# A change to a kernel

A Trainium2 kernel in raw Bass. Each change is traced through the code before it is run; then its result is given, and at the end why.

## The inputs

From the reference program:

~~~python
kernel_name = 'mk_hybrid_d1_jaxref_r8_64d692'
~~~

The reference program's inputs, by name, type and shape:

~~~text
L0_attn_a_x: float32 [16, 256, 128]
L0_attn_a_wq: float32 [128, 128]
L0_attn_a_bq: float32 [128]
L0_attn_a_wk: float32 [128, 128]
L0_attn_a_bk: float32 [128]
L0_attn_a_wv: float32 [128, 128]
L0_attn_a_bv: float32 [128]
L0_attn_a_wo: float32 [128, 128]
L0_attn_a_bo: float32 [128]
L0_attn_b_W_qkv: float32 [128, 384]
L0_attn_b_b_qkv: float32 [384]
L0_attn_b_W_proj: float32 [128, 128]
L0_attn_b_b_proj: float32 [128]
L0_ffn_Wr: float32 [128, 8]
L0_ffn_Wg: float32 [8, 128, 512]
L0_ffn_Wu: float32 [8, 128, 512]
L0_ffn_Wd: float32 [8, 512, 128]
~~~

## The kernel

This version passes the check below. Parts that the changes do not touch are left out, as marked.

~~~python
import math
import struct
from contextlib import ExitStack
import concourse.bass as bass
from concourse import mybir
F32 = mybir.dt.float32
BF16 = mybir.dt.bfloat16
I32 = mybir.dt.int32
ALU = mybir.AluOpType
ACT = mybir.ActivationFunctionType
AX_X = mybir.AxisListType.X
P = 128
B, T, D = 16, 256, 128
H, HD = 16, 8
NBLK = B * T // P
TERMS = 6
ROWS = TERMS * HD
E, HID = 8, 512
HB = HID // P
G = 2
HALF = NBLK // 2
SIZE = (16, 16)
BASE = (0, SIZE[0])
QUADS = (SIZE[0] // 4, SIZE[1] // 4)
TILES = 2 * NBLK + E - 1
OWN = 2 * SIZE[0] + E - 1
EARLY = 2 * SIZE[0] - E + 1
MIXED = OWN - EARLY
CST_DESC, CST_TILE, CST_HEAD, CST_TRIU = 0, E, E + TILES, E + TILES + P
# ... lines 30 to 35 left out
POS = [8 * (h // 8) + 4 * (h % 2) + (h % 8) // 2 for h in range(H)]
RING = 3
RSQRT_MAGIC = float(0x5F3759DF)
def blocks(n):
    return NBLK * (n // G) + BASE[n % G]
def quads(n):
    return blocks(n) // 4
def after(eng, sem, value):
    if isinstance(value, int) and value <= 0:
        return
    eng.wait_ge(sem, value)
class Layer:
    pass
def build(nc, A, out):
    with ExitStack() as ctx:
# ... lines 51 to 63 left out
        x = sb("x", [P, NBLK, D])
        cst = sb("cst", [P, CST_COLS])
        mean_rstd = sb("mean_rstd", [P, NBLK, 2])
        bn6 = sb("bn6", [P, NBLK, 6])
        nwt = sb("nwt", [P, 3, NBLK])
# ... lines 69 to 71 left out
        ones_row = sb("ones_row", [1, T])
# ... lines 73 to 79 left out
        vp = [sb(f"vp{r}", [P, 2, H, 32]) for r in range(RING)]
# ... lines 81 to 85 left out
        rden = sb("rden", [P, H])
# ... lines 87 to 90 left out
        junk = sb("junk", [P, 3, T])
        st = sb("st", [P, 4])
        row = sb("row", [1, 56])
        prow = sb("prow", [1, 8, H])
        half = sb("half", [1, 2, H])
        scb = [sb(f"scb{r}", [P, 2, H]) for r in range(RING)]
        neg_shift = [sb(f"neg_shift{r}", [8, 2]) for r in range(RING)]
        wg = sb("wg", [P, E * HID])
        wu = sb("wu", [P, E * HID])
        wd = sb("wd", [P, E * HID])
        wr = sb("wr", [P, E])
        xn = sb("xn", [P, NBLK, D])
        pT_rows = pT[:].rearrange("p a (b c) -> p (a b) c", c=D)
        def gathered(g, pair):
            return pT_rows[:, pair, :] if g == 0 else xn[:, pair, :]
# ... lines 106 to 109 left out
        lg = sb("lg", [P, SIZE[0], E])
        ea = sb("ea", [P, SIZE[0], E])
        eb = sb("eb", [P, SIZE[0], E])
        pick = [sb(f"pick{i}", [P, SIZE[0], E]) for i in range(2)]
        pickb = sb("pickb", [P, SIZE[0], E], BF16)
        counts = sb("counts", [P, 2, SIZE[0], E])
        v12 = sb("v12", [P, 3, SIZE[0]])
        e1 = sb("e1", [P, SIZE[0]])
        slotf = sb("slotf", [P, 2, SIZE[0]])
        slot = [sb(f"slot{g}", [P, 2, SIZE[g]], I32) for g in range(G)]
        wgt = [sb(f"wgt{g}", [P, 2, SIZE[g]]) for g in range(G)]
# ... lines 121 to 127 left out
        cmpt = sb("cmpt", [1, max(OWN, TILES - EARLY), E])
        tef = sb("tef", [1, TILES])
        tem = sb("tem", [1, TILES])
        te = sb("te", [1, TILES], I32)
        xin = [sb(f"xin{i}", [P, D]) for i in range(2)]
        xTt = [sb(f"xTt{i}", [P, P]) for i in range(2)]
        sg = [sb(f"sg{i}", [P, HID]) for i in range(2)]
        wgc = [sb(f"wgc{i}", [P, HID]) for i in range(2)]
        wuc = [sb(f"wuc{i}", [P, HID]) for i in range(2)]
        hT = [sb(f"hT{i}", [P, HB, P]) for i in range(2)]
        ysb = [sb(f"ysb{i}", [P, D]) for i in range(2)]
        xg = dram("xg", (TILES * P, D))
        eo = dram("eo", (TILES * P, D))
# ... lines 141 to 150 left out
        s_chain = sem("s_chain")
# ... lines 152 to 160 left out
        r_sem = {n: sem("R_" + n) for n in ["xn", "T_ps", "T", "lg_ps", "lg", "d12", "e12", "pickb", "cnt_ps", "cnt",
                                            "slots", "x"]}
        r_scat = [sem(f"R_scat{g}") for g in range(G)]
        r_gat = [sem(f"R_gat{q}") for q in range(NBLK // 4)]
        f_sem = {n: sem("F_" + n) for n in ["T_ps", "xT", "wg", "wu", "g", "u", "silu", "h", "y_ps", "y"]}
# ... lines 166 to 172 left out
        SEMS = ["w", "w_vo", "wp", "bcol_ps", "bcol", "xs", "xT_ps", "xT", "qk_ps", "qk", "split", "scr_w", "stack",
                "S", "mx", "mxu", "mT", "m1", "m2", "mscr", "mrow", "ST", "exp", "pT", "PV", "oT", "tO_ps",
                "rden", "on", "onT_ps", "onT", "y", "x1", "v_ps", "v",
# ... lines 176 to 189 left out
        LA = layer("A", True)
        LB = layer("B", False)
        LB.s["pT"] = LB.s["exp"]
        def kcols(L):
            return 384 if L.causal else 512
        def pe_setup(pe, L):
# ... lines 196 to 198 left out
            for o in range(2):
                last = nc.tensor.matmul(psM[:, o:o + 1], L.b_perm[0:1, o, :], ones_row[0:1, 0:1],
# ... lines 201 to 236 left out
        def pe_step(pe, L, j, c, P_, V_, S_, T_, O_):
# ... lines 238 to 259 left out
            def out_transposes(qb):
                for q in range(4):
                    last = nc.tensor.transpose(psN[:, q * P:(q + 1) * P], oT[:, q, qb * P:(qb + 1) * P], ident[:])
                last.then_inc(s["tO_ps"], 1)
# ... lines 264 to 274 left out
            for h in range(H):
# ... lines 276 to 291 left out
                if S_:
                    if h == 0:
                        after(pe, s["stack"], 64 * (bS + 1))
                    after(pe, s["mx"], 16 * bS + h - 1)
                    last_s = scores(0)
                if T_:
                    if h % 8 == 0:
                        after(pe, s["mrow"], 32 * (2 * bT + h // 8 + 1))
                    after(pe, s["exp"], 16 * bT + h - 1)
# ... lines 301 to 314 left out
                if h == 1:
                    if T_:
                        after(pe, s["mxu"] if L.causal else s["mx"], (2 if L.causal else 16) * (bT + 1))
                        after(pe, s["x1"], 2 * bO)
# ... lines 319 to 321 left out
                if h == 1 and S_ and not L.causal:
                    after(pe, s["pool"], PCH * (j - 1))
                    after(pe, s["v"], bS)
                    after(pe, s["row"], 4 * j if P_ else 4 * min(j, B))
                    nc.tensor.matmul(psM[:, 0:2 * H], ones_row[0:1, 0:P],
                                     prow[0:1, 0:2, :].rearrange("p a h -> p (a h)"),
                                     start=True, stop=True, skip_group_check=True)
                    for u in range(2):
                        last = nc.tensor.matmul(psM[0:8, 2 * H + u:2 * H + u + 1],
                                                prow[0:1, 2, 8 * u:8 * u + 8], ones_row[0:1, 0:1],
# ... lines 332 to 337 left out
                if h == 12 and V_:
# ... lines 339 to 343 left out
                    else:
                        after(pe, s["qk"], 2 * B)
# ... lines 346 to 354 left out
                if h == 4 and O_:
# ... lines 356 to 358 left out
                    else:
                        after(pe, s["x1"], 2 * bO)
# ... lines 361 to 365 left out
                if h == 9 and S_:
                    after(pe, s["mxu"] if L.causal else s["mx"], 2 * bS + 1 if L.causal else 16 * bS + 8)
                    after(pe, s["qk"], 2 * (j + 1) if P_ else 2 * B)
# ... lines 369 to 372 left out
                if h == 11 and O_:
                    after(pe, s["x1"], 2 * bO + 1)
# ... lines 375 to 381 left out
        def act_setup(act, L):
            act.wait_ge(L.s["bcol_ps"], 1)
            nc.scalar.activation(L.b_col[:], psM[:, 0:2], ACT.Copy).then_inc(L.s["bcol"], 1)
            act.wait_ge(L.s["bcol"], 1)
        def act_xT(act, L, j):
            after(act, L.s["xT_ps"], j + 1)
            after(act, L.s["v_ps"], j - 2)
            nc.scalar.activation(xT[j % 3][:], psM[:, 0:T], ACT.Copy).then_inc(L.s["xT"], 1)
# ... lines 390 to 401 left out
        def act_sum(act, L, j, i):
# ... lines 403 to 408 left out
            nc.scalar.activation(junk[:, i - 1, :], src, ACT.Square if i == 1 else ACT.Abs,
                                 accum_out=st[:, i:i + 1]).then_inc(s["col"], 1)
        def act_step(act, L, j, c, P_, V_, S_, T_, O_):
# ... lines 412 to 415 left out
            def split_copy(i):
# ... lines 417 to 420 left out
                nc.scalar.activation(part[:, :, i, :], src[:], ACT.Copy).then_inc(s["split"], 1)
            def high_max(b, u, ring):
                after(act, s["mT"], 2 * b + u + 1)
                after(act, s["mscr"], 16 * (2 * b + u))
                if L.causal:
                    nc.scalar.activation(mrow[0:8, 0, :], (psM, psN)[u][0:8, 0:T], ACT.Copy).then_inc(s["m1"], 1)
# ... lines 427 to 430 left out
            def evac_oT(b, half):
                after(act, s["PV"], 4 * b + 2 * half + 2)
                after(act, s["tO_ps"], 2 * b)
                nc.scalar.activation(oT[:, 2 * half:2 * half + 2, :], psO[half][:].rearrange("p (a t) -> p a t", a=2),
                                     ACT.Copy).then_inc(s["oT"], 1)
            def evac_onT(qb):
                after(act, s["onT_ps"], 2 * bO + qb + 1)
                after(act, s["y"], 2 * bO + qb)
                nc.scalar.activation(onT[:], psN[:, 0:P], ACT.Copy).then_inc(s["onT"], 1)
            for h in range(H):
# ... lines 441 to 456 left out
                if T_:
# ... lines 458 to 460 left out
                    if L.causal:
                        nc.scalar.activation(pT[:, g % 8, 0:cols], psT[g % 2][:, 0:cols], ACT.Exp,
                                             scale=float(HD) ** -0.5).then_inc(s["exp"], 1)
                    else:
                        i = POS[g]
                        r = (c - 3) % 3
                        nc.scalar.activation(pT[:, g % 8, 0:cols], psT[g % 2][:, 0:cols], ACT.Exp,
                                             scale=scb[r][:, 0, i:i + 1],
                                             bias=scb[r][:, 1, i:i + 1]).then_inc(s["exp"], 1)
# ... lines 470 to 485 left out
        def dve_xs(dve, L, j):
            after(dve, L.s["xT_ps"], j)
            for k in range(2):
                blk = 2 * j + k
                ins = nc.vector.tensor_scalar(xs[:, k, :].unsqueeze(1), x[:, bass.ds(blk, 1), :],
                                              mean_rstd[:, bass.ds(blk, 1), 0:1].rearrange("p a b -> p (a b)"),
                                              mean_rstd[:, bass.ds(blk, 1), 1:2].rearrange("p a b -> p (a b)"),
# ... lines 493 to 519 left out
        def dve_step(dve, L, j, c, P_, V_, S_, T_, O_):
# ... lines 521 to 523 left out
            C_ = not L.causal and 0 <= j - 1 < B
# ... lines 525 to 536 left out
            def normalise(qb):
                after(dve, s["tO_ps"], 2 * bO + qb + 1)
# ... lines 539 to 542 left out
                nc.vector.tensor_tensor(out=on[:].rearrange("p (h c) -> p h c", c=HD), in0=o4[:, :, 0:HD],
                                        in1=rden[:].unsqueeze(2).to_broadcast([P, H, HD]),
                                        op=ALU.mult).then_inc(s["on"], 1)
            def residual(qb):
                after(dve, s["y"], 2 * bO + qb + 1)
                after(dve, s["xb"], bO + 1)
                blk = x[:, bass.ds(2 * bO + qb, 1), :]
                nc.vector.tensor_tensor(out=blk, in0=blk, in1=psN[:, P:2 * P].unsqueeze(1),
                                        op=ALU.add).then_inc(s["x1"], 1)
            for h in range(H):
                if L.causal and ((h == 8 and S_) or (h == 0 and T_)):
                    b, u = (bS, 0) if h == 8 else (bT, 1)
                    after(dve, s["mx"], 16 * b + 8 * u + 8)
# ... lines 556 to 558 left out
                if S_:
# ... lines 560 to 568 left out
                    nc.vector.tensor_reduce(mx3[:, u, 0:n, pos:pos + 1].rearrange("p a b -> p (a b)"),
                                            psS[h % 2][:, 0:kcols(L)].rearrange("p (a k) -> p a k", a=n),
                                            AX_X, ALU.max).then_inc(s["mx"], 1)
# ... lines 572 to 581 left out
                if h == 1 and S_ and not L.causal:
                    r = (c - 2) % 3
                    after(dve, s["bc_ps"], j - 1)
                    after(dve, s["exp"], 16 * (j - 5) + 16)
                    nc.vector.tensor_copy(scb[r][:].rearrange("p a h -> p (a h)"),
                                          psM[:, 0:2 * H]).then_inc(s["bc"], 1)
                    nc.vector.tensor_copy(neg_shift[r][:], psM[0:8, 2 * H:2 * H + 2]).then_inc(s["bc"], 1)
# ... lines 589 to 617 left out
        def pool_chain(pool, L, b):
# ... lines 619 to 621 left out
            inf_x = row[0:1, 48:49].to_broadcast([1, H])
# ... lines 623 to 651 left out
        def pool_step(pool, L, j, c, P_, V_, S_, T_, O_):
# ... lines 653 to 666 left out
            if not L.causal and 0 <= j - 1 < B:
# ... lines 668 to 672 left out
            if not L.causal:
                L.pool_hook(pool, j, H)
            if L.causal and T_:
                for h in range(H):
                    after(pool, s["exp"], 16 * bT + h + 1)
# ... lines 678 to 708 left out
        def sp_step(sp, L, j, c, P_, V_, S_, T_, O_):
# ... lines 710 to 722 left out
            stack = 0 <= j - 1 < B
# ... lines 724 to 737 left out
        def pipeline(step, eng, L, first=0):
            def flags(j):
                return [0 <= j < B] + [0 <= j - d < B for d in (2, 2, 3, 4)]
            for j in range(first, B + 4):
# ... lines 742 to 764 left out
        def tiles_done(p, l, count):
            return 16 * (l * ((TILES + 1 - p) // 2) + (count + 1 - p) // 2)
        def ffn_over(eng, l):
            eng.wait_ge(f_sem["y"], TILES * (l + 1))
            for i in range(2):
                eng.wait_ge(f_st[i], tiles_done(i, l, TILES))
        def layer_over(eng, L):
            s = L.s
            for name, count in (("x1", 2 * B), ("y", 2 * B), ("exp", 16 * B), ("PV", 4 * B), ("oT", 2 * B),
                                ("onT", 2 * B), ("stack", 64 * B), ("mrow", 64 * B), ("v", B), ("split", 4 * B),
                                ("pT", 16 * B)):
                eng.wait_ge(s[name], count)
# ... lines 777 to 781 left out
        AHEAD = TILES - 10
# ... lines 783 to 788 left out
        ROUTE_LN, ROUTE_T, ROUTE_LG, ROUTE_PICK, ROUTE_CNT, ROUTE_SUM, ROUTE_BASE, ROUTE_SLOT = 0, 1, 2, 3, 4, 5, 6, 7
        POOL_COPIES = ROUTE_SLOT + 2
# ... lines 791 to 804 left out
        def dve_tokens(dve, n, lo, hi):
            for k in range(lo, hi):
                nc.vector.tensor_scalar(xn[:, k, :], x[:, k, :], mean_rstd[:, k, 0:1], mean_rstd[:, k, 1:2],
                                        ALU.subtract, ALU.mult).then_inc(r_sem["xn"], 1)
        def pe_tokens(pe, n, i):
            g, r = n % G, r_sem
# ... lines 811 to 817 left out
        def pe_logits(pe, n, i):
            r = r_sem
# ... lines 820 to 825 left out
        def pe_counts(pe, n):
            r, w = r_sem, SIZE[n % G] * E
# ... lines 828 to 832 left out
        def pe_route(pe, l, k):
            n, free = 2 * l + 1, l * TILES + k + 1
            if k in (ROUTE_T, ROUTE_LG, ROUTE_CNT):
                pe.wait_ge(f_sem["xT"], free)
            if k == ROUTE_T:
                pe_tokens(pe, n, QUADS[1] - 1)
            if k == ROUTE_LG:
                pe_logits(pe, n, QUADS[1] - 1)
            if k == ROUTE_CNT:
                pe_counts(pe, n)
            for b in range(2 if l == 0 else 0):
                if k in (AHEAD_XT[b], AHEAD_QK[b], AHEAD_QSUM[b], AHEAD_ROWS[b]):
                    pe.wait_ge(f_sem["xT"], min(free, (l + 1) * TILES))
                if k == AHEAD_XT[b]:
                    pe_xT(pe, LB, b)
                if k == AHEAD_QK[b]:
                    pe_qk(pe, LB, b)
                if k == AHEAD_QSUM[b]:
                    pe_qsum(pe, LB, b)
                if k == AHEAD_ROWS[b]:
                    pe_rows(pe, LB, b)
        def act_tokens(act, n, i):
            r = r_sem
            act.wait_ge(r["T_ps"], quads(n) + i + 1)
            after(act, r["lg_ps"], quads(n) + max(i - 3, 0))
            nc.scalar.activation(xnT[i % 4][:], psM[:], ACT.Copy).then_inc(r["T"], 1)
        def act_weights(act, n):
            r = r_sem
            act.wait_ge(r["d12"], n + 1)
            size = SIZE[n % G]
            nc.scalar.activation(e1[:, 0:size], v12[:, 2, 0:size], ACT.Exp).then_inc(r["e12"], 1)
# ... lines 864 to 871 stand in the diff
                if k == AHEAD_QK[b]:
                    act_sum(act, LB, b, 3)
                    act_qk(act, LB, b, 0)
                    act_qk(act, LB, b, 1)
                if k == AHEAD_ABS[b]:
                    act_abs(act, LB, b)
                    act_sum(act, LB, b, 1)
                if k == AHEAD_QSUM[b]:
                    act_sum(act, LB, b, 2)
        def dve_counts(dve, n):
            r = r_sem
            dve.wait_ge(r["cnt_ps"], n + 1)
            size = SIZE[n % G]
            nc.vector.tensor_copy(counts[:, :, 0:size, :],
                                  psM[:, 0:2 * size * E].rearrange("p (a k e) -> p a k e", a=2, e=E)).then_inc(r["cnt"], 1)
            dve.wait_ge(r["cnt"], n + 1)
        def dve_logits(dve, n, lo, hi, count):
            r = r_sem
            dve.wait_ge(r["lg_ps"], quads(n) + hi)
            c0, c1 = 4 * E * lo, 4 * E * hi
            nc.vector.tensor_copy(lg[:].rearrange("p k e -> p (k e)")[:, c0:c1],
                                  logit_bank(n, hi - 1)[:, c0:c1]).then_inc(r["lg"], 1)
            dve.wait_ge(r["lg"], count)
        def dve_route(dve, l, k):
            n = 2 * l + 1
            late = NBLK - 4 - BASE[1]
            if k == ROUTE_LN:
                dve_ln_stats(dve, NBLK - 4, NBLK, s_ln[n])
                dve.wait_ge(s_ln[n], 2)
                dve_tokens(dve, n, NBLK - 4, NBLK)
            if k == ROUTE_LG:
                dve_logits(dve, n, QUADS[1] - 1, QUADS[1], LG_COPIES[n] + 2)
            if k == ROUTE_PICK:
                dve_pick(dve, n, 0, late, SIZE[1])
                dve_pick(dve, n, 1, late, SIZE[1])
# ... lines 907 to 913 stand in the diff
                dve_route_part(dve, n, 4)
                dve_route_part(dve, n, 5)
            if k == ROUTE_SLOT:
                dve_route_part(dve, n, 6)
            if k == ROUTE_SLOT + 1:
                dve_route_part(dve, n, 7)
            if k == ROUTE_SLOT + 2:
                dve_route_part(dve, n, 8)
            for b in range(2 if l == 0 else 0):
                if k == AHEAD_QSUM[b]:
                    dve_qmax(dve, LB, b)
                if k == AHEAD_ROWS[b]:
                    dve_rows(dve, LB, b)
            if l == 0 and k == AHEAD_ROWS[0] + 2:
                dve_seed(dve, LB, 0)
        def dve_pick(dve, n, i, lo, hi):
            shape = [P, hi - lo, E]
            desc = cst[:, CST_DESC:CST_DESC + E].unsqueeze(1).to_broadcast(shape)
            lgs, ea_, pick_ = (t[:, lo:hi, :] for t in (lg, ea, pick[i]))
            v, last = v12[:, i, lo:hi], slotf[:, 0, lo:hi]
            link(nc.vector.tensor_reduce(v, lgs, AX_X, ALU.max))
            link(nc.vector.tensor_tensor(out=ea_, in0=lgs, in1=v.unsqueeze(2).to_broadcast(shape), op=ALU.is_equal))
            link(nc.vector.tensor_tensor(out=ea_, in0=ea_, in1=desc, op=ALU.mult))
            link(nc.vector.tensor_reduce(last, ea_, AX_X, ALU.max))
# ... lines 938 to 942 left out
        def dve_picked(dve, n):
            size = SIZE[n % G]
            nc.vector.tensor_tensor(out=pickb[:, 0:size, :], in0=pick[0][:, 0:size, :], in1=pick[1][:, 0:size, :],
                                    op=ALU.add).then_inc(r_sem["pickb"], 1)
            nc.vector.tensor_tensor(out=v12[:, 2, 0:size], in0=v12[:, 1, 0:size], in1=v12[:, 0, 0:size],
                                    op=ALU.subtract).then_inc(r_sem["d12"], 1)
        def dve_route_part(dve, n, stage):
            g = n % G
            r = r_sem
            size = SIZE[g]
# ... lines 953 to 1026 left out
            if stage == 7:
# ... lines 1028 to 1030 left out
                nc.vector.tensor_copy(slot[g][:], sf).then_inc(r["slots"], 1)
# ... lines 1032 to 1037 left out
            if stage == 8 and g == 0:
# ... lines 1039 to 1043 left out
                link(nc.vector.tensor_scalar(tef[:, 0:EARLY], tef[:, 0:EARLY], float(E - 1), float(HID),
                                             ALU.min, ALU.mult))
                nc.vector.tensor_copy(te[:, 0:EARLY], tef[:, 0:EARLY]).then_inc(r["slots"], 1)
            if stage == 8 and g == 1:
                passed(2, EARLY, TILES)
# ... lines 1049 to 1054 left out
                link(nc.vector.tensor_scalar(late, late, float(E - 1), float(HID), ALU.min, ALU.mult))
                nc.vector.tensor_copy(te[:, EARLY:], late).then_inc(r["slots"], 1)
        def pool_scatter(pool, n, pair):
            g, k, i = n % G, pair // 2, pair % 2
            if pair == 0:
                pool.wait_ge(r_sem["slots"], 2 * n + 1)
            nc.gpsimd.indirect_dma_start(
                xg, bass.IndirectOffsetOnAxis(ap=slot[g][:, i, k:k + 1], axis=0),
                xn[:, BASE[g] + k, :], None).then_inc(r_scat[g], 16)
        def pool_gather(pool, n, pair):
            g, k, i = n % G, pair // 2, pair % 2
            if pair == 0:
                for p in range(2):
                    pool.wait_ge(f_st[p], tiles_done(p, n // G, (OWN, TILES)[g]))
            if pair == (2 * HALF, 0)[g]:
                for q in range(G):
                    pool.wait_ge(r_scat[q], 16 * 2 * SIZE[q] * (n // G + 1))
            nc.gpsimd.indirect_dma_start(
                gathered(g, pair), None, eo[0:(OWN, TILES)[g] * P, :],
                bass.IndirectOffsetOnAxis(ap=slot[g][:, i, k:k + 1], axis=0)
                ).then_inc(r_gat[(BASE[g] + k) // 4], 16)
        def pool_ffn(pool, l):
            n0 = l * TILES
            pool.wait_ge(r_sem["slots"], 4 * l + 2)
            for t in range(POOL_COPIES):
                e = expert(pool, l, t)
# ... lines 1081 to 1087 stand in the diff
                pool_gather(pool, 2 * l, pair)
            if l == 0:
                pool_xb(pool, LB, 0)
                pool_split(pool, LB, 0)
                pool_xb(pool, LB, 1)
                pool_chain(pool, LB, 0)
                pool_split(pool, LB, 1)
        def dve_add_expert(g, k, i):
            blk = x[:, BASE[g] + k, :]
            nc.vector.scalar_tensor_tensor(out=blk, in0=gathered(g, 2 * k + i), scalar=wgt[g][:, i, k:k + 1],
                                           in1=blk, op0=ALU.mult, op1=ALU.add).then_inc(r_sem["x"], 1)
        def dve_combine_0(dve, l, k):
            if k % 4 == 0:
                dve.wait_ge(r_gat[k // 4], 16 * 8 * (l + 1))
            dve_add_expert(0, k, 0)
            dve.wait_ge(r_sem["x"], 2 * (NBLK * l + k) + 1)
            dve_add_expert(0, k, 1)
        def dve_combine_1(dve, l, q):
            dve.wait_ge(r_gat[QUADS[0] + q], 16 * 8 * (l + 1))
            for i in range(2):
                for k in range(4 * q, 4 * q + 4):
                    dve_add_expert(1, k, i)
                dve.wait_ge(r_sem["x"], 2 * blocks(2 * l + 1) + 8 * q + 4 * (i + 1))
        def tile_loop(step, eng, l, before=None, behind=None):
            for k in range(TILES + 2):
# ... lines 1113 to 1117 left out
        def live(k, d):
            return 0 <= k + d < TILES
        def expert(eng, l, t):
            if t == EARLY:
                eng.wait_ge(r_sem["slots"], 4 * l + 4)
            return eng.value_load(te[0:1, t:t + 1], min_val=0, max_val=(E - 1) * HID)
        def pe_tile(pe, l, k, p):
            f, n0 = f_sem, l * TILES
            def tokens(t, p):
                after(pe, f_ld[p], tiles_done(p, l, t + 1))
                after(pe, f["xT"], n0 + t)
                if t == ROUTE_T + 1:
                    after(pe, r_sem["T"], quads(2 * l + 2))
                if t == ROUTE_LG + 1:
                    after(pe, r_sem["lg"], LG_COPIES[2 * l + 1] + 2)
                if t == ROUTE_CNT + 1:
                    after(pe, r_sem["cnt"], 2 * l + 2)
# ... lines 1135 to 1140 left out
                        after(pe, LB.s["qsum"], b + 1)
                    if t == AHEAD_ROWS[b] + 1:
                        after(pe, LB.s["row"], 4 * (b + 1))
                nc.tensor.transpose(psM[:, 0:P], xin[p][:], ident[:]).then_inc(f["T_ps"], 1)
            if k == 0:
                tokens(0, 0)
            if live(k, 0):
                after(pe, f["xT"], n0 + k + 1)
                after(pe, f["wg"], n0 + k + 1)
                after(pe, f["silu"], n0 + k - 1)
                for hb in range(HB):
                    cols = slice(hb * P, (hb + 1) * P)
                    last = nc.tensor.matmul(psS[p][:, cols], wgc[p][:, cols], xTt[p][:],
                                            start=True, stop=True, skip_group_check=True)
                last.then_inc(f["g"], 1)
                after(pe, f["wu"], n0 + k + 1)
                after(pe, f["h"], n0 + k - 1)
                for hb in range(HB):
                    cols = slice(hb * P, (hb + 1) * P)
                    last = nc.tensor.matmul(psT[p][:, cols], wuc[p][:, cols], xTt[p][:],
                                            start=True, stop=True, skip_group_check=True)
                last.then_inc(f["u"], 1)
            if live(k, 1):
                tokens(k + 1, 1 - p)
# ... lines 1165 to 1190 stand in the diff
                nc.scalar.activation(sg[p][:], psS[p][:], ACT.Silu).then_inc(f["silu"], 1)
            if live(k, 1):
                tokens(k + 1, 1 - p)
        def dve_tile(dve, l, k, p):
            f, n0 = f_sem, l * TILES
            def weights(t, p):
                if t < POOL_COPIES:
                    return
                e = expert(dve, l, t)
                after(dve, f["wg"], n0 + t)
                after(dve, f["g"], n0 + t - 1)
                nc.vector.tensor_copy(wgc[p][:], wg[:, bass.ds(e, HID)]).then_inc(f["wg"], 1)
            if k == 0:
                weights(0, 0)
            if live(k, -2):
                after(dve, f["y_ps"], n0 + k - 1)
                after(dve, f_st[p], tiles_done(p, l, k - 2))
                nc.vector.tensor_copy(ysb[p][:], psN[:, 0:P]).then_inc(f["y"], 1)
            if live(k, 1):
                weights(k + 1, 1 - p)
            if live(k, 0):
                after(dve, f["silu"], n0 + k + 1)
                after(dve, f["u"], n0 + k + 1)
                after(dve, f["y_ps"], n0 + k - 1)
                nc.vector.tensor_tensor(out=hT[p][:].rearrange("p a c -> p (a c)"), in0=sg[p][:], in1=psT[p][:],
                                        op=ALU.mult).then_inc(f["h"], 1)
        def sp_tile(sp, l, k, p):
            f, n0 = f_sem, l * TILES
            if k == 0:
                for t in range(2):
                    after(sp, f["T_ps"], n0)
                    sp.dma_start(xin[t][:], xg[t * P:(t + 1) * P, :]).then_inc(f_ld[t], 16)
            if live(k, 2):
                row0 = (k + 2) * P
                after(sp, f["T_ps"], n0 + k + 1)
                sp.dma_start(xin[p][:], xg[row0:row0 + P, :]).then_inc(f_ld[p], 16)
            if live(k, -2):
                row0 = (k - 2) * P
                after(sp, f["y"], n0 + k - 1)
                sp.dma_start(eo[row0:row0 + P, :], ysb[p][:]).then_inc(f_st[p], 16)
        block = ctx.enter_context(nc.Block())
        def load_layer(sp, L, weights, biases):
            for i, (w, b) in enumerate(zip(weights, biases)):
                done = L.s["w"] if i < 2 else L.s["w_vo"]
                sp.dma_start(L.w_in[:, i, :], w).then_inc(done, 16)
                row_ = b.rearrange("(a n) -> a n", a=1)
                sp.dma_start(L.b_in[0:1, i, :] if i < 2 else L.b_wide[:, i - 2, :],
                             row_ if i < 2 else row_.to_broadcast([P, D])).then_inc(done, 16)
        def sp_ffn(sp, l):
            def dispatched(g):
                sp.wait_ge(r_scat[g], 16 * 2 * SIZE[g] * (l + 1))
            dispatched(0)
            if l > 0:
                for q in range(NBLK // 4):
                    sp.wait_ge(r_gat[q], 16 * 8 * l)
            for k in range(TILES + 2):
                if l == 0 and k in (AHEAD + 6, AHEAD + 7):
                    sp_terms(sp, LB, 0, k - AHEAD - 6)
                if l == 0 and k in (AHEAD + 8, AHEAD + 9):
                    sp_stack(sp, LB, 0, k - AHEAD - 8)
                if k == EARLY - 2:
# ... lines 1252 to 1258 stand in the diff
                if l == 1 and j < 7:
                    lo, hi = {0: (0, 2), 1: (2, 4), H: (4, 7)}[h]
                    for pair in range(7 * (j - 2) + lo, min(7 * (j - 2) + hi, 2 * SIZE[1])):
                        pool_gather(pool, 1, pair)
                if l == 0 and (j, h) in FIRST_SCATTERS:
                    pair = FIRST_SCATTERS.index((j, h))
                    if pair == 0:
                        pool.wait_ge(s_zfill, 16 * 8)
# ... lines 1267 to 1272 stand in the diff
                    for k in range(SIZE[0]):
                        nc.gpsimd.tensor_scalar(xn[:, k, :], x[:, k, :], mean_rstd[:, k, 0:1], mean_rstd[:, k, 1:2],
                                                ALU.subtract, ALU.mult).then_inc(r_sem["xn"], 1)
                if l == 1 and j in (17, 18) and h == 0:
                    for i in range(H):
                        pool.wait_ge(s["exp"], 16 * (j - 3) + i + 1)
                        pool_scatter(pool, 2, 16 * (j - 17) + i)
            return hook
        def sp_beside(sp, j, point):
            experts = slice(2 * point, 2 * point + 2)
            if j in (3, 4):
                w, name = ((wg, "L0_ffn_Wg"), (wu, "L0_ffn_Wu"))[j - 3]
                sp.dma_start(w[:].rearrange("p (e h) -> p e h", e=E)[:, experts, :],
                             A[name].rearrange("e c h -> c e h")[:, experts, :]).then_inc(s_wffn, 16)
            if j == 5:
                for e in (2 * point, 2 * point + 1):
                    sp.dma_start(wd[:, e * HID:(e + 1) * HID].rearrange("p (k d) -> p k d", k=HB),
                                 A["L0_ffn_Wd"][e].rearrange("(k p) d -> p k d", p=P)).then_inc(s_wffn, 16)
            if j == 6:
                if point == 0:
                    sp.wait_ge(LA.s["bcol_ps"], 1)
                done = LB.s["w"] if point < 2 else LB.s["w_vo"]
                lo, hi = point * D, (point + 1) * D
                w = A["L0_attn_b_W_proj"] if point == 3 else A["L0_attn_b_W_qkv"][:, lo:hi]
# ... lines 1297 to 1303 left out
            if j in (13, 14):
                sp.wait_ge(s_zero, 1)
                part8 = 4 * (j - 13) + point
                t0, t1 = (TILES * part8 // 8, TILES * (part8 + 1) // 8)
                sp.dma_start(xg.rearrange("(t p) d -> p t d", p=P)[:, t0:t1, :],
                             zero[:].unsqueeze(1).to_broadcast([P, t1 - t0, D])).then_inc(s_zfill, 16)
        def pe_beside(l):
            L, n = (LA, LB)[l], 2 * l
            def hook(pe, j, h):
# ... lines 1313 to 1320 left out
                if l == 0 and j == 15:
                    if h == 0:
                        pe_tokens(pe, 0, 2)
                    if h == 1:
                        pe.wait_ge(r_sem["T"], 3)
                    if h == 3:
                        pe.wait_ge(L.s["xT"], B)
                        pe_tokens(pe, 0, 3)
                    if h == 4:
                        pe.wait_ge(r_sem["T"], 4)
# ... lines 1331 to 1337 left out
                    if h == 10:
                        pe.wait_ge(r_sem["lg"], 1)
# ... lines 1340 to 1342 left out
                if l == 0 and j == 16 and h == 0:
                    pe.wait_ge(r_sem["cnt"], 1)
                if l == 1 and j == 16:
                    if h == 2:
                        pe.wait_ge(L.s["v"], B - 2)
                        pe.wait_ge(L.s["bc"], 2 * (B - 1))
# ... lines 1349 to 1354 left out
                    if h == 10:
                        pe.wait_ge(r_sem["lg"], LG_COPIES[n] + 1)
                    if h == 11:
                        pe.wait_ge(L.s["m2"], 2 * (B - 1) - 1)
                        pe_counts(pe, n)
                        pe.wait_ge(r_sem["cnt"], n + 1)
                if j == 19 and h in (0, 2, 4):
                    if h == 0:
                        pe.wait_ge(L.s["v"], B)
                    pe_tokens(pe, n + 1, h // 2)
                if j == 19 and h in (3, 6, 9):
                    if h == 3:
                        pe.wait_ge(L.s["oT"], 2 * B - 1)
                    pe_logits(pe, n + 1, h // 3 - 1)
                if l == 0 and j == 19 and h == 10:
                    pe.wait_ge(r_sem["slots"], 2)
                    pe.wait_ge(r_sem["T"], quads(1) + 3)
                    pe_setup(pe, LB)
            return hook
        def act_beside(l):
            FIRST = ((14, 15), (15, 0), (15, 1), (15, 4))
            def hook(act, j, h):
                if l == 0 and (j, h) in FIRST:
                    act_tokens(act, 0, FIRST.index((j, h)))
                if l == 0 and j == 15 and h == 14:
                    act_weights(act, 0)
                if l == 1 and j == 16 and 3 <= h < 7:
                    act_tokens(act, 2, h - 3)
                if l == 1 and j == 16 and h == 11:
# ... lines 1384 to 1389 stand in the diff
        def dve_beside(l):
            n = 2 * l
            def hook(dve, j, h):
                x1 = (LA, LB)[l].s["x1"]
                if l == 0 and j == 1 and h == 1:
                    dve.wait_ge(s_xrest, 16)
                    dve_ln_stats(dve, 4, HALF, s_lnA)
                    dve.wait_ge(s_lnA, 2)
                if l == 0 and j == 5 and h == 0:
                    dve.wait_ge(s_xlast, 16)
                if l == 0 and j == 5:
                    dve_ln_at(dve, h, HALF, HALF, s_lnA, 3)
                if l == 0 and j == 1 and h == 15:
                    dve.wait_ge(s_mset, 2 * RING)
                    nc.vector.memset(half[0:1, 0, :], -0.5).then_inc(s_half, 1)
                    nc.vector.memset(half[0:1, 1, :], 1.5).then_inc(s_half, 1)
                    dve.wait_ge(s_cst, 16)
                    nc.vector.memset(onesb[:], 1.0).then_inc(s_half, 1)
# ... lines 1408 to 1413 stand in the diff
                    if h == 0:
                        dve.wait_ge(x1, HALF)
                    dve_ln_at(dve, h, 0, HALF, s_ln[0], 1)
                if l == 0 and j == 14:
                    if h % 4 == 1:
                        dve_tokens(dve, 0, h - 1, h + 3)
                if l == 0 and j == 15:
                    if h == 9:
                        dve_logits(dve, 0, 0, QUADS[0], 1)
                    if h in (10, 11):
                        dve_route_part(dve, 0, h - 10)
                    if h == 15:
                        dve_counts(dve, 0)
                        dve_route_part(dve, 0, 2)
                if l == 0 and j == 16 and h < 6:
                    dve_route_part(dve, 0, h + 3)
                if l == 1 and j == 14:
                    if h == 0:
                        dve.wait_ge(x1, SIZE[0])
                    dve_ln_at(dve, h, 0, SIZE[0], s_ln[2], 1)
                if l == 1 and j == 16 and h in (8, 9):
                    if h == 8:
                        dve_logits(dve, n, 0, QUADS[0], LG_COPIES[n] + 1)
                    dve_route_part(dve, n, h - 8)
                if l == 1 and j == 16 and h == 11:
                    dve_counts(dve, n)
                if l == 1 and j == 16 and h == 12:
                    dve_route_part(dve, n, 2)
                if l == 1 and j == 16 and 13 <= h < 16:
                    dve_route_part(dve, n, h - 10)
                if l == 1 and j == 17 and h < 3:
                    dve_route_part(dve, n, h + 6)
                if j == 18 and h in (6, 8):
                    if h == 6:
                        dve.wait_ge(x1, NBLK - 4)
                        dve_ln_stats(dve, SIZE[0], NBLK - 4, s_ln[n + 1])
                        dve.wait_ge(s_ln[n + 1], 1)
                    else:
                        dve_tokens(dve, n + 1, SIZE[0], NBLK - 4)
                if j == 19 and h == 10:
                    dve_logits(dve, n + 1, 0, QUADS[1] - 1, LG_COPIES[n + 1] + 1)
                    dve_pick(dve, n + 1, 0, 0, NBLK - 4 - BASE[1])
                if j == 19 and h == 13:
                    dve_pick(dve, n + 1, 1, 0, NBLK - 4 - BASE[1])
# ... lines 1458 to 1460 left out
        LA.sp_hook = sp_beside
        for l, L in enumerate((LA, LB)):
            L.pe_hook, L.act_hook, L.dve_hook, L.pool_hook = pe_beside(l), act_beside(l), dve_beside(l), pool_beside(l)
        def dve_behind(dve, l, k):
# ... lines 1465 to 1471 left out
            if l == 0:
                if at == 10:
                    dve.wait_ge(r_sem["x"], 2 * 4)
# ... lines 1475 to 1478 left out
                if at == 27:
                    dve.wait_ge(r_sem["x"], 2 * HALF)
# ... lines 1481 to 1486 left out
        def _(sp):
            sp.dma_start(x[:, 0:4, :], x_dram[:, 0:4, :]).then_inc(s_xin, 16)
            load_layer(sp, LA, [A["L0_attn_a_w" + c] for c in "qkvo"], [A["L0_attn_a_b" + c] for c in "qkvo"])
# ... lines 1490 to 1492 left out
            pipeline(sp_step, sp, LA)
# ... lines 1494 to 1496 left out
            for lo, hi in ((0, HALF),) + tuple((k, k + 4) for k in range(HALF, NBLK, 4)):
                sp.wait_ge(r_sem["x"], 2 * (NBLK + hi))
                sp.dma_start(out_dram[:, lo:hi, :], x[:, lo:hi, :]).then_inc(s_out, 16)
            sp.wait_ge(s_out, 16 * 5)
        @block.gpsimd
        def _(pool):
            nc.gpsimd.memset(ident[:], 0.0).then_inc(s_const, 1)
            nc.gpsimd.memset(trib[:], 0.0).then_inc(s_const, 1)
            pool.wait_ge(s_const, 2)
            nc.gpsimd.affine_select(out=ident[:], in_=ident[:], compare_op=ALU.not_equal, fill=1.0, base=0,
                                    pattern=[[-1, P]], channel_multiplier=1).then_inc(s_const, 1)
            nc.gpsimd.affine_select(out=trib[:], in_=trib[:], compare_op=ALU.is_ge, fill=NEG, base=0,
                                    pattern=[[-1, P]], channel_multiplier=1).then_inc(s_const, 1)
            for r in range(RING):
                if r == 0:
                    nc.gpsimd.memset(zero[:], 0.0).then_inc(s_zero, 1)
                ins = nc.gpsimd.memset(kst[r][:].rearrange("p t q -> p (t q)").bitcast(F32), MINUS_ONES)
            pipeline(pool_step, pool, LA)
            pool_ffn(pool, 0)
            pool.wait_ge(s_half, 2)
            pipeline(pool_step, pool, LB, 2)
            pool_ffn(pool, 1)
            for pair in range(2 * SIZE[1]):
                pool_gather(pool, 3, pair)
        @block.scalar
        def _(act):
# ... lines 1523 to 1531 stand in the diff
                    pipeline(act_step, act, LB, 2)
        @block.vector
        def _(dve):
            nc.vector.memset(ones_row[:], 1.0).then_inc(s_const_dve, 1)
            dve.wait_ge(s_xin, 16)
            dve_ln_stats(dve, 0, 4, s_lnA)
            dve.wait_ge(s_lnA, 1)
            dve.wait_ge(s_const, 4)
            nc.vector.tensor_copy(identb[:], ident[:]).then_inc(s_const_dve, 1)
# ... lines 1541 to 1551 stand in the diff
        def _(pe):
            pe.wait_ge(s_const, 4)
# ... lines 1554 to 1560 stand in the diff
                if l == 0:
                    ffn_over(pe, 0)
                    pipeline(pe_step, pe, LB, 2)
def constants():
    import numpy as np
    c = np.zeros((P, CST_COLS), np.float32)
    c[:, CST_DESC:CST_DESC + E] = E - np.arange(E)
    c[:, CST_TILE:CST_TILE + TILES] = P * np.arange(TILES)
    p = np.arange(P)
    c[:, CST_HEAD:CST_HEAD + P] = p[:, None] // HD == p[None, :] // HD
    c[:, CST_TRIU:CST_TRIU + P] = p[:, None] < p[None, :]
    return c
_INS = ['L0_attn_a_x', 'L0_attn_a_wq', 'L0_attn_a_bq', 'L0_attn_a_wk', 'L0_attn_a_bk', 'L0_attn_a_wv',
        'L0_attn_a_bv', 'L0_attn_a_wo', 'L0_attn_a_bo', 'L0_attn_b_W_qkv', 'L0_attn_b_b_qkv',
        'L0_attn_b_W_proj', 'L0_attn_b_b_proj', 'L0_ffn_Wr', 'L0_ffn_Wg', 'L0_ffn_Wu', 'L0_ffn_Wd']
_OUTS = [((16, 256, 128), 'float32')]
def kernel(**inputs):
    import numpy as _np
    import concourse.bacc as _bacc
    from concourse import mybir as _mybir
    from concourse.bass_utils import run_bass_kernel_spmd as _run
    nc = _bacc.Bacc("TRN2", target_bir_lowering=False, num_devices=1)
    arrays, args = {}, {}
    for name in _INS:
        a = _np.ascontiguousarray(inputs[name])
# ... lines 1586 to 1594 left out
~~~

## The check

Each version is built for the chip and then run in the instruction-level simulator with its race detector on. The run must end, and the outputs must be finite and agree with the reference within bounds. A version can fail by a data race, a semaphore race, a deadlock, NaN or inf, wrong values, a read of memory that it has not written, or a refusal by the build. The simulator fills memory that was never written with NaN and refuses most reads of bytes that still belong to an earlier tile.

## Change 1, to the kernel above

~~~diff
--- before.py
+++ after.py
@@ -864,8 +864,6 @@
         def act_route(act, l, k):
             if k == ROUTE_T:
                 act_tokens(act, 2 * l + 1, QUADS[1] - 1)
-            if k == ROUTE_CNT:
-                act_weights(act, 2 * l + 1)
             for b in range(2 if l == 0 else 0):
                 if k == AHEAD_XT[b]:
                     act_xT(act, LB, b)
@@ -907,7 +905,6 @@
                 dve_picked(dve, n)
             if k == ROUTE_CNT:
                 dve_counts(dve, n)
-                dve_route_part(dve, n, 2)
             if k == ROUTE_SUM:
                 dve_route_part(dve, n, 3)
             if k == ROUTE_BASE:
@@ -1081,7 +1078,10 @@
                 after(pool, f_sem["g"], n0 + t - 1)
                 nc.gpsimd.tensor_copy(wgc[t % 2][:], wg[:, bass.ds(e, HID)]).then_inc(f_sem["wg"], 1)
             for pair in range(2 * SIZE[1]):
-                pool.wait_ge(f_sem["y"], n0 + ROUTE_SLOT - 1 + pair // 2)
+                if pair % 2 == 0:
+                    pool.wait_ge(f_sem["y"], n0 + ROUTE_SLOT - 1 + pair // 2)
+                else:
+                    pool.wait_ge(f_sem["u"], n0 + ROUTE_SLOT + 1 + pair // 2)
                 pool_scatter(pool, 2 * l + 1, pair)
             for pair in range(2 * SIZE[0]):
                 pool.wait_ge(f_sem["y"], n0 + OWN + 2 * pair // 3 + 1)
@@ -1165,26 +1165,27 @@
             if live(k, -1):
                 e = expert(pe, l, k - 1)
                 after(pe, f["h"], n0 + k)
+                if k == 1:
+                    pe.wait_ge((LA, LB)[l].s["x1"], NBLK)
                 after(pe, f["y"], n0 + k - 1)
                 for hb in range(HB):
                     last = nc.tensor.matmul(psN[:, 0:P], hT[1 - p][:, hb, :], wd[:, bass.ds(e + hb * P, P)],
                                             start=(hb == 0), stop=(hb == HB - 1))
                 last.then_inc(f["y_ps"], 1)
+        def act_wuc(act, l, t):
+            e = expert(act, l, t)
+            after(act, f_sem["u"], l * TILES + t - 1)
+            nc.scalar.activation(wuc[t % 2][:], wu[:, bass.ds(e, HID)], ACT.Copy).then_inc(f_sem["wu"], 1)
         def act_tile(act, l, k, p):
             f, n0 = f_sem, l * TILES
             def tokens(t, p):
                 after(act, f["T_ps"], n0 + t + 1)
                 after(act, f["u"], n0 + t - 1)
                 nc.scalar.activation(xTt[p][:], psM[:, 0:P], ACT.Copy).then_inc(f["xT"], 1)
-            def weights(t, p):
-                e = expert(act, l, t)
-                after(act, f["u"], n0 + t - 1)
-                nc.scalar.activation(wuc[p][:], wu[:, bass.ds(e, HID)], ACT.Copy).then_inc(f["wu"], 1)
             if k == 0:
-                weights(0, 0)
                 tokens(0, 0)
-            if live(k, 1):
-                weights(k + 1, 1 - p)
+            if k > 0 and live(k, 1):
+                act_wuc(act, l, k + 1)
             if live(k, 0):
                 after(act, f["g"], n0 + k + 1)
                 after(act, f["h"], n0 + k - 1)
@@ -1252,7 +1253,8 @@
                     dispatched(1)
                 sp_tile(sp, l, k, k % 2)
         FIRST_SCATTERS = [(16, h) for h in range(6, H + 1, 2)]
-        FIRST_SCATTERS += [(j, h) for j in (17, 18) for h in range(1, H + 1) if h % 3 > 0]
+        FIRST_SCATTERS += [(17, h) for h in range(1, H + 1) if h % 3 > 0]
+        FIRST_SCATTERS += [(18, h) for h in range(1, H + 1) if h % 4 > 0]
         def pool_beside(l):
             s = (LA, LB)[l].s
             def hook(pool, j, h):
@@ -1267,6 +1269,7 @@
                     pool_scatter(pool, 0, pair)
                 if l == 0 and j == 19 and h == 0:
                     for pair in range(len(FIRST_SCATTERS), 2 * SIZE[0]):
+                        pool.wait_ge(s["tO_ps"], 2 * B - 1 - 2 * (2 * SIZE[0] - 1 - pair))
                         pool_scatter(pool, 0, pair)
                 if l == 1 and j == 15 and h == 1:
                     pool.wait_ge(s_ln[2], 1)
@@ -1384,6 +1387,12 @@
                     act_weights(act, 2)
                 if j == 19 and h in (1, 3, 5):
                     act_tokens(act, 2 * l + 1, h // 2)
+                if j == 19 and h in (8, 10):
+                    if h == 8:
+                        act.wait_ge(r_sem["slots"], 4 * l + 2)
+                    act_wuc(act, l, (h - 8) // 2)
+                if j == 19 and h == 15:
+                    nc.scalar.activation(junk[0:1, 0, 0:1], ones_row[0:1, 0:1], ACT.Silu)
                 if l == 0 and j == 19 and h == 14:
                     act_setup(act, LB)
             return hook
@@ -1408,6 +1417,8 @@
                     nc.vector.tensor_copy(triu[:], cst[:, CST_TRIU:CST_TRIU + P]).then_inc(s_half, 1)
                 if l == 1 and (j, h) in ((4, 4), (5, 4), (6, 4), (7, 2)):
                     dve_combine_1(dve, 0, j - 4)
+                if l == 1 and (j, h) == (2, 12):
+                    dve_route_part(dve, 1, 2)
                 if l == 1 and j == 7:
                     dve_ln_at(dve, h, SIZE[0], SIZE[1], s_lnB, 3)
                 if l == 0 and j == 13:
@@ -1523,9 +1534,8 @@
             act_setup(act, LA)
             pipeline(act_step, act, LA)
             for l in range(2):
-                layer_over(act, (LA, LB)[l])
-                act.wait_ge(r_sem["slots"], 4 * l + 2)
                 tile_loop(act_tile, act, l, before=act_route)
+                act_weights(act, 2 * l + 1)
                 if l == 0:
                     ffn_over(act, 0)
                     act.wait_ge(r_sem["x"], 2 * HALF)
@@ -1541,11 +1551,11 @@
             dve_setup(dve, LA)
             pipeline(dve_step, dve, LA)
             for l in range(2):
-                layer_over(dve, (LA, LB)[l])
                 dve.wait_ge(r_sem["slots"], 4 * l + 2)
                 tile_loop(dve_tile, dve, l, before=dve_route, behind=dve_behind)
                 if l == 0:
                     pipeline(dve_step, dve, LB, 2)
+            dve_route_part(dve, 3, 2)
             for q in range(QUADS[1]):
                 dve_combine_1(dve, 1, q)
         @block.tensor
@@ -1554,7 +1564,9 @@
             pe_setup(pe, LA)
             pipeline(pe_step, pe, LA)
             for l in range(2):
-                layer_over(pe, (LA, LB)[l])
+                s = (LA, LB)[l].s
+                pe.wait_ge(s["exp"], 16 * B)
+                pe.wait_ge(s["mx"], 16 * B)
                 pe.wait_ge(r_sem["slots"], 4 * l + 2)
                 pe.wait_ge(LB.s["bcol"], 1)
                 tile_loop(pe_tile, pe, l, before=pe_route)
~~~

### Trace

1. The hunks, in diff order.
- `act_route`: drops `act_weights` for odd n (`v12`, `e1`, `e12`).
- `dve_route`: drops part 2 for odd n.
- `pool_ffn`: odd pairs wait on `u` instead of `y`.
- `pe_tile`: adds an `x1` wait before the first `psN` matmul.
- `act_wuc`: is split out of `act_tile` (`wuc`, `wu`, `te`), and k=0 no longer copies.
- `FIRST_SCATTERS` is repaced, and the leftover scatters wait on `tO_ps`.
- ACT hook at j=19: two `act_wuc` calls and a one-element Silu into `junk`.
- DVE hook: part 2 of n=1 at (2,12).
- ACT body: loses `layer_over` and the slots wait, and gains `act_weights` after the loop.
- DVE body: loses `layer_over`, and part 2 of n=3 comes after the loop.
- PE body: `layer_over` becomes waits on `exp` and `mx`.

2. Weights for n=1. `act_weights(act, 1)` waits for `d12` at 2, which `dve_picked` raises inside the DVE tile loop, and then writes `e1`. Is part 2 early enough? It is traced at layer B (2,12), and the first `dve_combine_1(dve, 0, 0)` is at (4,4). The next `dve_picked` (n=2) comes at j=16. For n=3, part 2 comes directly before `dve_combine_1(dve, 1, 0)`. The body of part 2 is left out, so whether its last write is waited for cannot be read. Nothing printed faults it.

3. Pool pacing. TILES = 71, OWN = 39, EARLY = 25, ROUTE_SLOT = 7. Pair 0 waits for `y` at n0+6, pair 1 for `u` at n0+8, and pair 31 for `u` at n0+23. Can that lock against SP? SP waits for all group 1 scatters at k = EARLY-2 = 23, before loading tile 25. `u` at 23 needs tile 22, and tile 24 was already loaded at k=22. Pair 30 needs `y` at 21, that is tile 20, whose `ysb[0]` needs the store of tile 18, issued at SP k=20. No cycle.

4. Scatter list. Six at j=16, eleven at j=17 and twelve at j=18 make 29, leaving pairs 29, 30 and 31. Their thresholds are 31-4 = 27, 29 and 31. `tO_ps` reaches 32 over the layer. The value 31 is the first half of bO=15, which PE makes at j=19. That needs `x1` at 30 and the last PV, whose Pool part belongs to j=18, before this hook. No printed dependence returns to Pool's j=19.

5. `wuc` counts. The hook copies t=0 (h=8) and t=1 (h=10). `act_tile` then copies k+1 for k=1..69, which is tiles 2..70. The total is 71 per layer, as PE's `wu` waits of n0+k+1 need. Could layer 1's t=0 overwrite `wuc[0]` while tile 70, also even, is read? `after(u, 71+0-1)` covers only tiles 0..69. But ACT ran `ffn_over(act, 0)`, which waits for `y` at 71, and `y` of tile 70 follows its `u`. This closes.

6. Reads of `te` and `wu` in the hook. `act.wait_ge(r_sem["slots"], 4 * l + 2)` comes before the h=8 copy, so `te[0:EARLY]` is written. It is raised by DVE at j=16 (l=0) or j=17 (l=1), before ACT's j=19. The `s_wffn` wait for `wu` is in left-out code, and Pool's `wg` copies show the same slots wait in front of them. No printed line faults it.

7. Silu warm-up. It reads `ones_row[0:1, 0:1]`, which DVE wrote at the start. PE's setup matmul used that row, and ACT waited for that matmul's `bcol_ps`. The output is in `junk`, ACT scratch in the printed lines. SBUF operands on one partition are legal for ScalarE. This closes.

8. PE entering the tile loop. `psM`: the tail `pe_logits` calls need the third `T`, and `bcol` covers the setup columns. `psS[0]`: last read by the max reductions, and `mx` at 256 is awaited. `psT[0]`: read by the exps, and `exp` at 256 is awaited. `psN`: first written at k=1 after `x1` at 32, behind the last residual, itself behind the normalise and the `onT` evacuation. `pe_logits` at k=2 follows PE's wait for `h` at n0+1, which DVE raises after its tail logit copy. PE closes.

9. DVE entering the tile loop. Old order: pipeline, `layer_over` (with `x1` at 2*B = 32), slots, `tile_loop`. New order: pipeline, slots, `tile_loop`. At k=0, `dve_route` runs `dve_ln_stats(dve, NBLK - 4, NBLK, s_ln[n])`, which reads `x[:, 28:32, :]`. Blocks 30 and 31 are written by `residual(0)` and `residual(1)` of bO=15 at j=19: `out=blk ... .then_inc(s["x1"], 1)`, on the same VectorE. What orders that read behind the write of block 31?

10. Candidates for the ordering. The slots wait is for 2 (or 6), met since j=16 (or 17), so it says nothing about the residual. The linked operations of `dve_pick` are at h=10 and h=13. PE starts `out_transposes(1)` only at h=11, after `x1` at 2*bO+1. Normalise, the transpose of `on`, ACT's evacuation and the projection follow, so `residual(1)` should sit after h=13, though its call is left out. The new `x1` wait is on PE only. The `s_ln` wait in `dve_route` comes after the statistics. Other calls place the wait in the caller: `dve.wait_ge(x1, NBLK - 4)` before the j=18 statistics.

11. Is VectorE order enough? The Trainium skill's VectorE page says the DRAIN does not make a same-engine read-after-write safe, and that a semaphore or an intervening operation removes the stale read it measured. Statistics of blocks 28..30 may intervene on silicon, but a race detector needs an ordering, and the printed code waits on its own completions before dependent reads (`link`, `cnt`, `lg`, `x`). The bodies of `dve_ln_stats` and the end of `dve_step` are left out, so a wait there would rescue it.

12. Other waits lost with `layer_over`. For ACT, the tile loop writes `xTt`, `sg`, `wuc` and `xnT`, which have their own waits. The ahead work on layer B from k=61 reuses attention buffers, but PE had already waited for the last `stack` and `mrow`, and ACT and DVE trail it. These close.

13. Weighing. Counts, deadlock and PSUM reuse close. The open place is block 31 of `x`: VectorE writes it in the last residual, and VectorE reads it in the k=0 statistics after the only shown `x1` wait on that path was removed. It would be met at the end of layer A on every schedule, unless a left-out line waits. The forecast is a data race on `x`.

Verdict before the run: it fails with a data race (chance of passing: 36 in 100).

### Result

The version failed with a data race.

~~~text
RaceCondition: Single-core race (core 0)
READ(x) without proper synchronization with prior op WRITE(x) which is DVE instruction #820, but this READ is only synchronized with DVE instructions through #819.
Prior Instruction I-11717 : DVE TensorTensor wait:S[A_xb]>=16 out=[dt.float32@x_set+3968:[[4096, 128], [1, 128]]] in=[dt.float32@x_set+3968:[[4096, 128], [1, 128]], dt.float32@psN_set+128:[[512, 128], [1, 128]]] op=AluOpType.add  update:S[A_x1]++1
Current Instruction I-11722 : DVE BNStats out=[dt.float32@bn6_set+186:[[192, 128], [1, 6]]] in=[dt.float32@x_set+3968:[[4096, 128], [1, 128]]]  update:S[s_chain]++1
~~~

## Trying a fix

Step 9 found this fault. Offset 3968 is 31 * 128, block 31 of `x`: I-11717, DVE instruction #820, raises `A_x1`, while I-11722 is synchronized only through #819. The repair must make VectorE wait for `x1` at NBLK before those statistics, in both layers.

~~~diff
--- before.py
+++ after.py
@@ -895,4 +895,5 @@
             late = NBLK - 4 - BASE[1]
             if k == ROUTE_LN:
+                dve.wait_ge((LA, LB)[l].s["x1"], NBLK)
                 dve_ln_stats(dve, NBLK - 4, NBLK, s_ln[n])
                 dve.wait_ge(s_ln[n], 2)
~~~

The last residual brings `x1` to 2 * B = NBLK = 32, and the wait covers its write of block 31 before BNStats reads it. It cannot deadlock, since that residual is earlier in VectorE's own stream. The remaining risk is a second race: part 2 of n=3 now stands directly before `dve_combine_1(dve, 1, 0)`, which reads `wgt`, and the end of part 2 is left out. Other waits dropped with `layer_over` seem covered, so a pass is more likely than not. Chance of passing: 77 in 100.

The patched version passed the check.

The pass confirms that the added wait cures the race on `x`. The statistics of block 31 need the last residual anyway, and every hunk of the change stays. The forecast's worry over part 2 of n=3 was a guess at left-out lines; the check reported no race there. No hunk was run alone, and the patched version was not run on a chip.

## Why change 1 failed

The rule comes from the message: on VectorE, an earlier place in the same engine's stream does not count as synchronization, so a read needs a wait or an explicit drain that covers the completion of the write.

Before the change, `layer_over(dve, (LA, LB)[l])` gave that wait, ahead of `tile_loop`. The slots wait that was left counts only earlier routing.

Chip, not run: the Trainium skill's VectorE page says DRAIN does not make such a read safe, and also that one intervening VectorE operation removed the measured stale read. Statistics of other blocks likely stand between the two instructions, so harm stays unclear.

The trace in hindsight. The forecast of the trace was right. Step 9 decided it, by setting the old `x1` wait against the k=0 read and asking what orders the write of block 31; step 13 kept to that block. The recount agrees: 6 + 11 + 12 = 29 scatters, 2 + 69 = 71 `wuc` copies, thresholds 27, 29 and 31. Step 10 inferred the place of `residual(1)`, and step 11 left open a rescuing wait in left-out lines; the message settles that none covered the add. Steps 2 and 6 rested partly on left-out lines. The patched version's pass settles them for the checker, along with the other hunks it keeps.

To carry over. When a whole-layer wait is replaced by narrower ones, list for each engine what its first following instructions read, its own last writes included, and what they overwrite, and find what orders each; on VectorE that is a completion wait, or for its own accesses an explicit drain, not program order.
